# A change to a kernel

A Trainium2 kernel in Tile for eight cores. Each change is traced through the code before it is run; then its result is given, and at the end why.

## The inputs

From the reference program:

~~~python
kernel_name = 'mk_perceiver_d1_seqx_r4_761e1c'
~~~

The reference program's inputs, by name, type and shape, before any split over the cores:

~~~text
x: bfloat16 [2, 256, 256]
ctx_1024: bfloat16 [2, 4096, 256]
L0_xattn_w_q: bfloat16 [256, 256]
L0_xattn_w_kv: bfloat16 [256, 32]
L0_xattn_w_concat: bfloat16 [256, 256]
L0_attn_W_qkv: bfloat16 [256, 3072]
L0_attn_b_qkv: bfloat16 [3072]
L0_attn_W_out: bfloat16 [1024, 256]
L0_attn_b_out: bfloat16 [256]
L0_ffn_gate_w: bfloat16 [16, 256]
L0_ffn_gate_bias: bfloat16 [16]
L0_ffn_Wg: bfloat16 [16, 128, 256]
L0_ffn_Wu: bfloat16 [16, 128, 256]
L0_ffn_Wd: bfloat16 [16, 256, 128]
L0_ffn_Ws_g: bfloat16 [256, 256]
L0_ffn_Ws_u: bfloat16 [256, 256]
L0_ffn_Ws_d: bfloat16 [256, 256]
~~~

## The kernel

This version passes the check below. Parts that the changes do not touch are left out, as marked.

~~~python
import concourse.bass as bass
import concourse.tile as tile
from concourse import mybir
from concourse.masks import make_identity
BF = mybir.dt.bfloat16
F32 = mybir.dt.float32
ACT = mybir.ActivationFunctionType
ALU = mybir.AluOpType
AX = mybir.AxisListType
ET = mybir.EngineType
ALL = [list(range(8))]
R8 = ("core_a", "core_b", "hbm")
R4 = ("core_b", "hbm")
def input_shard_spec():
    return {
        "x": ("core_a", R4, None),
        "ctx_1024": ("core_a", R4, None),
        "L0_ffn_Wg": (R8, None, None),
        "L0_ffn_Wu": (R8, None, None),
        "L0_ffn_Wd": (R8, None, None),
        "L0_ffn_Ws_g": (R8, None),
        "L0_ffn_Ws_u": (R8, None),
        "L0_ffn_Ws_d": (R8, None),
    }
VW = 17
WG, WU, WD, WSG, WSU, WSD, WTOT = 0, 512, 1024, 1536, 1600, 1664, 1728
def kernel(tc, ins, outs):
    nc = tc.nc
    V, S, G, T, SP = nc.vector, nc.scalar, nc.gpsimd, nc.tensor, nc.sync
    mm = T.matmul
# ... lines 31 to 35 left out
    ):
        tiles = {}
        def tl(shape, dt, name):
            if name not in tiles:
                tiles[name] = cp.tile(shape, dt, name=name)
            return tiles[name]
        def bk(bank, name, dt=F32, n=1):
            return pp.tile([128, (512 if dt == F32 else 1024) * n], dt, offset=2048 * bank, name=name)
        x_in = tl([64, 256], BF, "x_in")
# ... lines 45 to 49 left out
        S.dma_start(out=ctx[:, 0:2, :], in_=csrc[:, 0:2, :])
        SP.dma_start(out=wkv[:], in_=ins["L0_xattn_w_kv"].rearrange("(c p) n -> p c n", p=128))
        S.dma_start(out=ctx[:, 2:4, :], in_=csrc[:, 2:4, :])
# ... lines 53 to 65 left out
        wc = tl([128, 2, 256], BF, "wc")
        wout = tl([128, 8, 256], BF, "wout")
        def kw(par, J):
            return (J // 2) * 4 + par * 2 + J % 2
        def late_loads():
            SP.dma_start(out=wqkv[:, :, 1024:2048], in_=wqs[:, :, 1024:2048])
            for hf in range(2):
                SP.dma_start(out=wc[64 * hf:64 * hf + 64], in_=ins["L0_xattn_w_concat"][128 * hf:128 * hf + 128].rearrange("(t p) n -> p t n", t=2))
            for s_ in range(2):
                for a_ in range(2):
                    SP.dma_start(out=wout[64 * s_:64 * s_ + 64, 4 * a_:4 * a_ + 4, :], in_=ins["L0_attn_W_out"].rearrange("(m s a d) n -> s a d m n", s=2, a=2, d=64)[s_, a_])
            SP.dma_start(out=wqkv[:, :, 0:1024], in_=wqs[:, :, 0:1024])
            SP.dma_start(out=wqkv[:, :, 2048:3072], in_=wqs[:, :, 2048:3072])
        bq = tl([128, 8], BF, "bq")
        bv = tl([128, 8], BF, "bv")
        bo = tl([1, 256], BF, "bo")
# ... lines 82 to 95 left out
        ident = tl([128, 128], BF, "ident")
# ... lines 97 to 100 left out
        G.affine_select(out=mask[:], in_=mask[:], compare_op=ALU.is_ge, fill=0.0, base=0, pattern=[[-16, 4]], channel_multiplier=1)
        G.affine_select(out=mask[:], in_=mask[:], compare_op=ALU.is_ge, fill=0.0, base=15, pattern=[[16, 4]], channel_multiplier=-1)
        pay = tl([128, 1024 + 8 * VW], BF, "pay")
        PA = 256 + 8 * VW
# ... lines 105 to 109 left out
        def kcol(ch):
            return ch * 128 if ch < 2 else PA + (ch - 2) * 128
        pv = pay[:, 256:PA].rearrange("p (c v) -> p c v", v=VW)
        G.memset(pv[:, :, 16:17], 1.0)
        onesm = tl([128, 128], BF, "onesm")
        G.memset(onesm[:], 1.0 / 256)
        ones1 = tl([1, 64], BF, "ones1")
# ... lines 117 to 131 left out
        g8 = tl([64, 8], F32, "g8")
        G.memset(g8[:], -1e30)
        def pe_warm(dst, n):
            for _ in range(n):
                mm(dst, lhsT=zer[:, 0:128], rhs=zer[:, 0:dst.shape[-1]], start=True, stop=True, skip_group_check=True)
# ... lines 137 to 145 left out
        G.tensor_tensor(out=rs[:], in0=ve[:], in1=mhalf[0:64, 0:1], op=ALU.pow)
# ... lines 147 to 150 left out
        ctxT = tl([128, 2, 1024], BF, "ctxT")
        def ctx_T(p, eng, bank):
            ps = bk(bank, f"cps{p}", BF)
            for k in range(2):
                for c in range(2):
                    T.transpose(ps[:, (c * 2 + k) * 128:(c * 2 + k + 1) * 128], ctx[:, 2 * p + k, c * 128:(c + 1) * 128], ident[:])
            eng(ctxT[:, :, p * 256:(p + 1) * 256], ps[:, 0:512].rearrange("p (c k) -> p c k", c=2))
        def ctx_K(p, eng, bank):
            ps = bk(bank, f"kps{p}")
            for c in range(2):
                mm(ps[0:64, 0:256], lhsT=wk8[:, c].rearrange("p a b -> p (a b)"), rhs=ctxT[:, c, p * 256:(p + 1) * 256], start=(c == 0), stop=(c == 1))
            eng(pay[0:64, kcol(2 * p):kcol(2 * p) + 256], ps[0:64, 0:256])
        vps_ = [None]
        def ctx_V(p):
            for ch in (2 * p, 2 * p + 1):
                for c in range(2):
                    mm(vps_[0][:, ch * 16:(ch + 1) * 16], lhsT=ctxT[:, c, ch * 128:(ch + 1) * 128], rhs=wkv[:, c, 16:32], start=(ch == 0 and c == 0), stop=(c == 1), skip_group_check=True)
        ctx_T(0, S.copy, 0)
        pe_warm(wz[:, 0:256], 1)
        ctx_T(1, S.copy, 1)
        tps = bk(5, "tps1", BF)
        for c in range(2):
            T.transpose(tps[:, c * 64:(c + 1) * 64], xn[:, c * 128:(c + 1) * 128], ident[0:64, 0:64])
        xnT = tl([128, 2, 64], BF, "xnT")
        V.tensor_copy(xnT[:].rearrange("p c f -> p (c f)"), tps[:, 0:128])
        pe_warm(wz[:, 0:256], 1)
        qps = bk(6, "qps")
        for ht in range(4):
# ... lines 179 to 181 left out
        for hf in range(2):
            V.tensor_tensor(
                out=Qbd[0:64, hf],
                in0=qps[0:64, hf * 128:(hf + 1) * 128].rearrange("p (o q) -> p o q", o=1).to_broadcast([64, 4, 128]),
                in1=mask[:].rearrange("p (b o) -> p b o", o=1).to_broadcast([64, 4, 128]), op=ALU.mult,
            )
        ko = [tl([128, PA], BF, f"koa{j}") for j in range(3)], [tl([128, 768], BF, f"kob{j}") for j in range(3)]
# ... lines 189 to 192 left out
        NIT = 32
        def kt(i, n=128):
            s_, ch = order[i]
            return pay[0:n, kcol(ch):kcol(ch) + 128] if s_ == 0 else (ko[0][s_ - 1][0:n, ch * 128:(ch + 1) * 128] if ch < 2 else ko[1][s_ - 1][0:n, (ch - 2) * 128:(ch - 1) * 128])
        def vt(i):
            s_, ch = order[i]
            return pv[:, ch, :] if s_ == 0 else ko[0][s_ - 1][:, 256 + ch * VW:256 + (ch + 1) * VW]
        sps, Pt = {}, {}
        units = [[(0, 0), (1, 0)], [(0, 1), (1, 1)]] + [[(c, 0), (c, 1)] for c in range(2, NIT)]
        def do_S(i):
            if i >= NIT:
                pe_warm(bk(6, f"wz{i}"), 2 if i == NIT else 1)
                return
            sps[i] = bk(2 * (i % 2), f"sps{i}", F32, 2)
            for u, (c, hf) in enumerate(units[i]):
                mm(sps[i][:, u * 512:(u + 1) * 512], lhsT=kt(c), rhs=Qbd[:, hf].rearrange("p a b -> p (a b)"), start=True, stop=True)
        def do_exp(i):
            Pt[i] = wp.tile([128, 1024], BF, name=f"P{i}", tag="P", bufs=7)
            S.activation(Pt[i][:], sps[i][:], ACT.Exp, scale=0.25)
        def ops_floor():
            mm(ops_[0][:, 0:8 * VW], lhsT=onesb[:], rhs=tinyx[:].rearrange("p a b -> p (a b)"), start=True, stop=False, skip_group_check=True)
        def do_PV(i):
            for u, (c, hf) in enumerate(units[i]):
                for rb in range(4):
                    j = hf * 4 + rb
                    mm(
                        ops_[0][:, j * VW:(j + 1) * VW], lhsT=Pt[i][:, (u * 4 + rb) * 128:(u * 4 + rb + 1) * 128], rhs=vt(c),
                        start=False, stop=(i == NIT - 1), skip_group_check=True,
                    )
        ctx_K(1, S.copy, 5)
# ... lines 223 to 239 left out
        tb = [0]
        def pt(name, dt=BF):
            tb[0] ^= 1
            return bk(5 + tb[0], name, dt)
        bg = {}
        def at(i):
            def deco(f):
                bg.setdefault(i, []).append(f)
                return f
            return deco
        every_a = tl([128, 8, PA], BF, "every_a")
        every_b = tl([64, 8, 768], BF, "every_b")
        def gather(dst, src, nm):
            with tc.collective(replica_groups=ALL, shared_outs=[dst], sems=1) as cc:
                n = cc.remote_dma_broadcast_einops(dst, src, remote_sem=cc.sems[0], repeat="R p f -> S p R f")
                cc.wait_inc(cc.sems[0], n, acquire=[dst])
        slots = {}
        @at(0)
        def _():
            with tc.collective(replica_groups=ALL, shared_outs=[every_a[:], every_b[:]], sems=2) as cc:
                n = cc.remote_dma_broadcast_einops(every_a[:], pay[:, 0:PA], remote_sem=cc.sems[0], repeat="R p f -> S p R f")
                m = cc.remote_dma_broadcast_einops(every_b[:], pay[0:64, PA:], remote_sem=cc.sems[1], repeat="R p f -> S p R f")
                G.memset(wqkv[0:1, 0, 1024:1026], 0.0)
                cc.wait_inc(cc.sems[0], n, acquire=[every_a[:]])
                cc.wait_inc(cc.sems[1], m, acquire=[every_b[:]])
            late_loads()
        @at(1)
        def _():
            pid = V.partition_id()
            for j in range(3):
                slots[j] = V.snap((pid // 4) * 4 + (pid + (j + 1)) % 4)
            slots["b"] = V.snap((pid // 4) * 4)
        def take(j, b):
            ev = every_b if b else every_a
            V.tensor_copy((ko[1][j][0:64] if b else ko[0][j][:]).rearrange("p (o f) -> p o f", o=1), ev[:, bass.ds(slots[j], 1), :])
# ... lines 275 to 279 left out
        def wtr(m, off):
            ps = pt(f"wps{m}")
            for e in range(2):
                for c in range(2):
                    k = e * 2 + c
                    T.transpose(ps[:, k * 128:(k + 1) * 128], wnat[:, m, e, c * 128:(c + 1) * 128] if m < 2 else wdn[:, e, c, :], ident[:])
            V.tensor_copy(wt[:, off:off + 512], ps[:, 0:512])
        at(6)(lambda: wtr(0, WG))
# ... lines 288 to 291 left out
        def _():
            ps = pt("wps3")
            for n in range(3):
                for c in range(2):
                    k = n * 2 + c
                    T.transpose(ps[:, k * 32:(k + 1) * 32], wsn[:, n, c * 128:(c + 1) * 128], ident[0:32, 0:32])
            V.tensor_copy(wt[:, WSG:WSG + 192], ps[:, 0:192])
            gather(wall[:], wt[:], "w")
            for m, off in ((0, WSG), (1, WSU)):
                for c in range(2):
                    G.tensor_copy(wsT[:, m, c, :].rearrange("p (r f) -> p r f", r=8), wall[:, :, off + c * 32:off + c * 32 + 32])
        wkT = tl([128, 8, 256], BF, "wkT")
        def wk_tr(J):
            ps = pt(f"wk{J}")
            for jj in range(2):
                j = J * 2 + jj
                for c in range(2):
                    T.transpose(ps[:, (jj * 2 + c) * 128:(jj * 2 + c + 1) * 128], wqkv[:, c, 1024 + j * 128:1024 + (j + 1) * 128], ident[:])
            V.tensor_scalar(out=wkT[:, 2 * J:2 * J + 2, :].rearrange("p a b -> p (a b)"), in0=ps[:, 0:512], scalar1=0.125, scalar2=None, op0=ALU.mult)
        for J in range(4):
            at(21 + 2 * J)(lambda J=J: wk_tr(J))
# ... lines 313 to 321 left out
        def _():
            V.tensor_scalar(out=xc[:], in0=x_in[:], scalar1=mv[:, 0:1], scalar2=None, op0=ALU.subtract)
            V.tensor_copy(xch[:], xc[:])
            V.tensor_tensor(out=xcl[:], in0=xc[:], in1=xch[:], op=ALU.subtract)
        bqx = tl([128, 8, 64], BF, "bqx")
        at(15)(lambda: V.tensor_copy(bqx[:], bq[:].rearrange("p (j o) -> p j o", o=1).to_broadcast([128, 8, 64])))
        @at(16)
        def _():
            V.reduce_sum(out=wmean[:, 0:2], in_=wc[:], axis=AX.X)
            V.tensor_scalar(out=wmean[:, 0:2], in0=wmean[:, 0:2], scalar1=1.0 / 256, scalar2=None, op0=ALU.mult)
            for t in range(2):
                V.tensor_scalar(out=wcc[:, t], in0=wc[:, t], scalar1=wmean[:, t:t + 1], scalar2=None, op0=ALU.subtract)
        def wo_mean(k4):
            V.reduce_sum(out=wmean[:, 2 + k4 * 4:6 + k4 * 4], in_=wout[:, 4 * k4:4 * k4 + 4], axis=AX.X)
            V.tensor_scalar(out=wmean[:, 2 + k4 * 4:6 + k4 * 4], in0=wmean[:, 2 + k4 * 4:6 + k4 * 4], scalar1=1.0 / 256, scalar2=None, op0=ALU.mult)
            for k in range(4 * k4, 4 * k4 + 4):
                V.tensor_scalar(out=woutc[:, k], in0=wout[:, k], scalar1=wmean[:, 2 + k:3 + k], scalar2=None, op0=ALU.subtract)
        at(17)(lambda: wo_mean(0))
        at(19)(lambda: wo_mean(1))
        acc = [None]
        gwT = tl([128, 2, 16], F32, "gwT")
        gb5 = tl([64, 16], F32, "gb5")
# ... lines 344 to 347 left out
        def _():
            V.reduce_sum(out=bmean[:], in_=bo[:], axis=AX.X)
            V.tensor_scalar(out=bmean[:], in0=bmean[:], scalar1=1.0 / 256, scalar2=None, op0=ALU.mult)
            V.tensor_scalar(out=boc[:], in0=bo[:], scalar1=bmean[:], scalar2=None, op0=ALU.subtract)
            V.tensor_copy(ident32[:], ident[0:64, 0:64])
            V.reduce_sum(out=gm1[:], in_=gw[:], axis=AX.X)
            V.tensor_scalar(out=gm1[:], in0=gm1[:], scalar1=1.0 / 256, scalar2=None, op0=ALU.mult)
            V.tensor_scalar(out=gwc[:], in0=gw[:], scalar1=gm1[:], scalar2=None, op0=ALU.subtract)
        def acc_start():
            acc[0] = bk(7, "acc")
            a = acc[0]
            for c in range(2):
                mm(a[:, c * 64:(c + 1) * 64], lhsT=xch[:, c * 128:(c + 1) * 128], rhs=ident[0:64, 0:64], start=(c == 0), stop=False, skip_group_check=True)
            for c in range(2):
                mm(a[:, c * 64:(c + 1) * 64], lhsT=xcl[:, c * 128:(c + 1) * 128], rhs=ident[0:64, 0:64], start=False, stop=False, skip_group_check=True)
            mm(a[0:64, 128:384], lhsT=ident[0:64, 0:64], rhs=x_in[:], start=False, stop=False, skip_group_check=True)
        def const_c(ks):
            for k in ks:
                for c in range(2):
                    mm(acc[0][:, c * 64:(c + 1) * 64], lhsT=woutc[:, k, c * 128:(c + 1) * 128], rhs=bv[:, k:k + 1].to_broadcast([128, 64]), start=False, stop=False, skip_group_check=True)
        def const_r(ks):
            for k in ks:
                mm(acc[0][:, 128:384], lhsT=bv[:, k:k + 1].to_broadcast([128, 128]), rhs=wout[:, k, :], start=False, stop=False, skip_group_check=True)
        @at(14)
        def _():
            ps = pt("gwp", F32)
            for c in range(2):
                T.transpose(ps[:, c * 16:(c + 1) * 16], gwc[:, c * 128:(c + 1) * 128], ident32[0:16, 0:16])
            mm(ps[0:64, 32:48], lhsT=ones1[:], rhs=gb[:], start=True, stop=True, skip_group_check=True)
            V.tensor_scalar(out=gwT[:].rearrange("p a b -> p (a b)"), in0=ps[:, 0:32], scalar1=0.5, scalar2=None, op0=ALU.mult)
            V.scalar_tensor_tensor(out=gb5[:], in0=idx[:], scalar=-2.0 ** -22, in1=ps[0:64, 32:48], op0=ALU.mult, op1=ALU.add)
            V.tensor_scalar(out=gb5[:], in0=gb5[:], scalar1=0.5, scalar2=None, op0=ALU.add)
        x1ps_ = [None]
        def x1_start():
            x1ps_[0] = bk(5, "x1ps")
            for c in range(2):
                mm(x1ps_[0][:, c * 64:(c + 1) * 64], lhsT=xch[:, c * 128:(c + 1) * 128], rhs=ident[0:64, 0:64], start=(c == 0), stop=False, skip_group_check=True)
        epsr = tl([1, 64], F32, "epsr")
        one_f = tl([1, 64], F32, "one_f")
        G.memset(epsr[:], 256e-5)
        G.memset(one_f[:], 1.0)
        for i in range(NIT):
            if i > 1:
                do_exp(i)
                do_S(i + 2)
            if i == 3:
                ops_floor()
            for k in ((), (), (), (0, 1), (2, 3), (4, 5))[i] if i < 6 else (i,):
                do_PV(k)
            for f in bg.get(i, ()):
                f()
        x3 = tl([64, 256], BF, "x3")
        okall = tl([128, 8, 8], BF, "okall")
        flag = tl([128, 1], mybir.dt.int32, "flag")
        negones = tl([8, 128], BF, "negones")
        G.memset(negones[:], -1.0)
        def true_max(ssb, Ps):
            id32 = tl([128, 128], F32, "id32")
            V.tensor_copy(id32[:], ident[:])
            mx = tl([128, 8], F32, "mx")
            for b in range(8):
                ps = bk(4 + b % 2, f"tmx{b}")
                for kc_ in range(2):
                    T.transpose(ps[:, kc_ * 128:(kc_ + 1) * 128], ssb[:, kc_, b * 128:(b + 1) * 128], id32[:])
                V.tensor_reduce(out=mx[:, b:b + 1], in_=ps[:, 0:256], op=ALU.max, axis=AX.X)
            mB = bk(0, "mB", F32, 2)
            for b in range(8):
                mm(mB[:, b * 128:(b + 1) * 128], lhsT=mx[:, b:b + 1].to_broadcast([128, 128]), rhs=id32[:], start=True, stop=True)
            for kc_ in range(2):
                V.tensor_tensor(out=ssb[:, kc_, :], in0=ssb[:, kc_, :], in1=mB[:], op=ALU.subtract)
                S.activation(Ps[:, kc_, :], ssb[:, kc_, :], ACT.Exp)
        def slow_cross():
            segs = [(pay[0:64, 0:256], pay[0:64, PA:PA + 768])] + [(ko[0][j][0:64, 0:256], ko[1][j][0:64, :]) for j in range(3)]
            mx4 = tl([128, 8, 4], F32, "mx4")
            for j in range(8):
                hf, rb = divmod(j, 4)
                for g4 in range(4):
# ... lines 425 to 427 left out
                    for lo, r in ((0, sa), (256, sb[:, 0:256]), (512, sb[:, 256:768])):
                        mm(ps[:, lo:lo + r.shape[-1]], lhsT=qb, rhs=r, start=True, stop=True, skip_group_check=True)
                    V.tensor_reduce(out=mx4[:, j, g4:g4 + 1], in_=ps[:], op=ALU.max, axis=AX.X)
            mxb = tl([128, 8], BF, "mxb")
            V.tensor_reduce(out=mxb[:], in_=mx4[:], op=ALU.max, axis=AX.X)
            mtp = bk(6, "mtp", BF)
            T.transpose(mtp[0:8, 0:128], mxb[:], ident[:])
            mT = tl([8, 128], BF, "mT")
            V.tensor_copy(mT[:], mtp[0:8, 0:128])
            maug = tl([8, 8, 128], BF, "maug")
            V.tensor_tensor(out=maug[:], in0=mT[:].rearrange("p (o q) -> p o q", o=1).to_broadcast([8, 8, 128]), in1=ident[0:8, 0:8].rearrange("p (j o) -> p j o", o=1).to_broadcast([8, 8, 128]), op=ALU.mult)
            mflat = maug[:].rearrange("p a b -> p (a b)")
            ops_[0] = bk(4, "ops2")
            ops_floor()
            for i in range(NIT):
# ... lines 443 to 447 left out
                P = wp.tile([128, 1024], BF, name=f"PS{i}", tag="P", bufs=7)
                S.activation(P[:], ps[:], ACT.Exp, scale=0.25)
                for j in range(8):
                    mm(ops_[0][:, j * VW:(j + 1) * VW], lhsT=P[:, j * 128:(j + 1) * 128], rhs=vt(i), start=False, stop=(i == NIT - 1), skip_group_check=True)
        def warm(n):
            for _ in range(n):
                mm(acc[0][:, 450:512], lhsT=zer[:, 0:128], rhs=zer[:, 0:62], start=False, stop=False, skip_group_check=True)
        def tail(slow):
            x1_start()
            x1ps = x1ps_[0]
            acc_start()
            a = acc[0]
            o3 = ops_[0][:, 0:8 * VW].rearrange("p (j v) -> p j v", v=VW)
            rdall = tl([128, 16, 1], F32, "rdall")
            rden = rdall[:, 0:8]
            V.reciprocal(rden, o3[:, :, 16:17])
            on = tl([128, 8, 16], BF, "on")
            V.tensor_tensor(out=on[:], in0=o3[:, :, 0:16], in1=rden.to_broadcast([128, 8, 16]), op=ALU.mult)
            ps = bk(6, "otp", BF)
            T.transpose(ps[:, 0:128], on[:].rearrange("p a b -> p (a b)"), ident[:])
            for c in range(2):
                mm(a[:, c * 64:(c + 1) * 64], lhsT=boc[:, c * 128:(c + 1) * 128], rhs=ones1[:], start=False, stop=False, skip_group_check=True)
            warm(8)
            oT = tl([128, 128], BF, "oT")
            V.tensor_copy(oT[:], ps[:, 0:128])
            for c in range(2):
                for t in range(2):
                    mm(x1ps[:, c * 64:(c + 1) * 64], lhsT=wcc[:, t, c * 128:(c + 1) * 128], rhs=oT[:, t * 64:(t + 1) * 64], start=False, stop=(t == 1), skip_group_check=True)
            x1T = tl([128, 2, 64], BF, "x1T")
            V.tensor_copy(x1T[:].rearrange("p a b -> p (a b)"), x1ps[:, 0:128])
# ... lines 478 to 485 left out
            gsc = tl([64, 64], F32, "gsc")
            V.scalar_tensor_tensor(out=gsc[:], in0=vps[0:64, 0:64], scalar=1.0 / 256, in1=ident32[:], op0=ALU.mult, op1=ALU.mult, accum_out=veb[:])
            rq = tl([64, 1], F32, "rq")
            G.tensor_tensor(out=rq[:], in0=veb[:], in1=mhalf[0:64, 0:1], op=ALU.pow)
# ... lines 490 to 497 left out
            rBp = bk(5, "rBp")
            mm(rBp[:, 0:64], lhsT=rq[:].to_broadcast([64, 128]), rhs=ident32[:], start=True, stop=True)
            for c in range(2):
                for t in range(2):
                    mm(a[:, c * 64:(c + 1) * 64], lhsT=wcc[:, t, c * 128:(c + 1) * 128], rhs=oT[:, t * 64:(t + 1) * 64], start=False, stop=False, skip_group_check=True)
            xT = tl([128, 2, 4, 64], BF, "xT")
            V.tensor_copy(xT[:].rearrange("p c r f -> p r c f"), ev2[:, bass.ds(slots["b"], 4), :].rearrange("p r (c f) -> p r c f", c=2))
            sqk = tl([128, 2, 4, 64], BF, "sqk")
            G.tensor_tensor(out=sqk[:], in0=xT[:], in1=xT[:], op=ALU.mult)
            QS = tl([128, 8, 64], BF, "QS")
            QR = tl([128, 8, 64], BF, "QR")
            for hf in range(2):
                sl = slice(4 * hf, 4 * hf + 4)
                V.tensor_tensor(out=QR[:, sl], in0=q2s[:, hf * 256:(hf + 1) * 256].rearrange("p (j q) -> p j q", j=4), in1=rBp[:, 0:64].rearrange("p (o q) -> p o q", o=1).to_broadcast([128, 4, 64]), op=ALU.mult)
            for hf in range(2):
                sl = slice(4 * hf, 4 * hf + 4)
                V.tensor_tensor(out=QS[:, sl], in0=QR[:, sl], in1=bqx[:, sl], op=ALU.add)
            def xk(c, kc_):
                return xT[:, c, 2 * kc_:2 * kc_ + 2, :].rearrange("p r f -> p (r f)")
            def v_mm(kc_, half, bank):
                vp = bk(bank, f"v{kc_}{half}")
                for c in range(2):
                    mm(vp[:], lhsT=xk(c, kc_), rhs=wqkv[:, c, 2048 + half * 512:2048 + (half + 1) * 512], start=(c == 0), stop=(c == 1))
                return vp
            def v_out(vp, kc_, half, act):
                o, i_ = vs[:, kc_, half * 8:(half + 1) * 8, 0:64], vp[:].rearrange("p (h d) -> p h d", d=64)
                if act:
                    S.activation(o, i_, ACT.Copy, scale=rk[:, kc_:kc_ + 1])
                else:
                    V.tensor_scalar(out=o, in0=i_, scalar1=rk[:, kc_:kc_ + 1], scalar2=None, op0=ALU.mult)
            vp00 = v_mm(0, 0, 6)
            vp01 = v_mm(0, 1, 4)
            gps = [[bk(0, "g00"), bk(1, "g01")], [bk(2, "g10"), bk(3, "g11")]]
            Gs = tl([128, 2, 1024], BF, "Gs")
            def g_mm(c):
                for j in range(8):
                    for hp in range(2):
                        mm(
                            gps[c][hp][:, j * 64:(j + 1) * 64],
                            lhsT=wkT[64 * hp:64 * hp + 64, j, c * 128:(c + 1) * 128],
                            rhs=QS[64 * hp:64 * hp + 64, j, :], start=True, stop=True, skip_group_check=True,
                        )
            g_mm(0)
            vkp = a[:, 448:450]
            for kc_ in range(2):
                for c in range(2):
                    mm(vkp[:, kc_:kc_ + 1], lhsT=sqk[:, c, 2 * kc_:2 * kc_ + 2, :].rearrange("p r f -> p (r f)"), rhs=onesm[:, 0:1], start=False, stop=(c == 1), skip_group_check=True)
            g_mm(1)
            vp10 = v_mm(1, 0, 5)
            vk = tl([128, 2], F32, "vk")
            rk = tl([128, 2], F32, "rk")
            S.copy(Gs[:, 0, 0:512], gps[0][0][:])
            V.tensor_copy(Gs[:, 0, 512:1024], gps[0][1][:])
            V.tensor_scalar(out=vk[:], in0=vkp[:, 0:2], scalar1=1e-5, scalar2=None, op0=ALU.add)
            G.tensor_tensor(out=rk[:], in0=vk[:], in1=mhalf[:, 0:2], op=ALU.pow)
            S.copy(Gs[:, 1, 0:512], gps[1][0][:])
            V.tensor_copy(Gs[:, 1, 512:1024], gps[1][1][:])
            Ps = tl([128, 2, 1024], BF, "Ps")
            ssb = tl([128, 2, 1024], F32, "ssb") if slow else None
            s2 = [bk(0, "s20", F32, 2), bk(2, "s21", F32, 2)]
            def s_mm(kc_, halves=(0, 1)):
                for c in range(2):
                    for half in halves:
                        mm(s2[kc_][:, half * 512:(half + 1) * 512], lhsT=xk(c, kc_), rhs=Gs[:, c, half * 512:(half + 1) * 512], start=(c == 0), stop=(c == 1))
            def s_out(kc_, cs=slice(0, 1024)):
                if slow:
                    S.activation(ssb[:, kc_, cs], s2[kc_][:, cs], ACT.Copy, scale=rk[:, kc_:kc_ + 1])
                else:
                    S.activation(Ps[:, kc_, cs], s2[kc_][:, cs], ACT.Exp, scale=rk[:, kc_:kc_ + 1], bias=m60[:])
            s_mm(0)
            v_out(vp00, 0, 0, False)
            v_out(vp01, 0, 1, False)
            s_out(0)
            s_mm(1, (0,))
            vp11 = v_mm(1, 1, 6)
            s_mm(1, (1,))
            s_out(1, slice(0, 512))
            s_out(1, slice(512, 1024))
            v_out(vp10, 1, 0, False)
            v_out(vp11, 1, 1, False)
            if slow:
                true_max(ssb, Ps)
            dsl = tl([1, 1], F32, "dsl")
            S.activation(dsl[:], g8[0:1, 0:1], ACT.Silu)
            o2 = tl([128, 8, 64], BF, "o2")
            rd2 = rdall[:, 8:16].rearrange("p (a j) o -> p a j o", a=2)
            o2T = tl([128, 4, 128], BF, "o2T")
            opt = [bk(0, "op0"), bk(1, "op1")]
            def pv2(aa, kc_):
                for jj in range(4):
                    for par in range(2):
                        col = jj * 65
                        pc = aa * 512 + (par * 4 + jj) * 64
                        mm(opt[aa][64 * par:64 * par + 64, col:col + 65], lhsT=Ps[:, kc_, pc:pc + 64], rhs=vs[:, kc_, 2 * (par * 4 + jj) + aa, :], start=False, stop=(kc_ == 1), skip_group_check=True)
            def o2_out(aa):
                opv = opt[aa][:, 0:260].rearrange("p (j v) -> p j v", v=65)
                V.reciprocal(rd2[:, aa], opv[:, :, 64:65])
                V.tensor_tensor(out=o2[:, 4 * aa:4 * aa + 4, :], in0=opv[:, :, 0:64], in1=rd2[:, aa].to_broadcast([128, 4, 64]), op=ALU.mult)
            def o2_T(aa, eng):
                ps = bk(2 + aa, f"o2t{aa}", BF)
                for J in range(2 * aa, 2 * aa + 2):
                    T.transpose(ps[:, (J % 2) * 128:(J % 2 + 1) * 128], o2[:, 2 * J:2 * J + 2, :].rearrange("p a b -> p (a b)"), ident[:])
                eng(o2T[:, 2 * aa:2 * aa + 2, :].rearrange("p a b -> p (a b)"), ps[:, 0:256])
            def o2_proj(aa):
                for J in range(2 * aa, 2 * aa + 2):
                    for par in range(2):
                        for c in range(2):
                            mm(a[:, c * 64:(c + 1) * 64], lhsT=woutc[:, kw(par, J), c * 128:(c + 1) * 128], rhs=o2T[:, J, par * 64:(par + 1) * 64], start=False, stop=(J == 3 and par == 1), skip_group_check=True)
            for aa in range(2):
                mm(opt[aa][:, 0:260], lhsT=onesb[:], rhs=tinys[:].rearrange("p a b -> p (a b)"), start=True, stop=False, skip_group_check=True)
                pv2(aa, 0)
            pv2(0, 1)
            o2_out(0)
            for t in range(2):
                mm(a[0:64, 128:384], lhsT=oT[:, t * 64:(t + 1) * 64], rhs=wc[:, t, :], start=False, stop=False, skip_group_check=True)
            mm(a[0:64, 128:384], lhsT=ones1[:], rhs=bo[:], start=False, stop=False, skip_group_check=True)
            pv2(1, 1)
            const_r((0, 1))
            o2_T(0, S.copy)
            o2_out(1)
            const_r((2, 3))
            o2_T(1, V.tensor_copy)
            o2_proj(0)
            const_r((4,))
            o2_proj(1)
            if not slow:
                ok1 = tl([128, 16], F32, "ok1")
                ok2 = tl([128, 16], F32, "ok2")
                okb = tl([128, 8], BF, "okb")
                rf = rdall[:].rearrange("p a b -> p (a b)")
                G.tensor_scalar(out=ok1[:], in0=rf, scalar1=1e-34, scalar2=None, op0=ALU.is_ge)
                G.tensor_scalar(out=ok2[:], in0=rf, scalar1=1e29, scalar2=None, op0=ALU.is_le)
                G.tensor_tensor(out=ok1[:], in0=ok1[:], in1=ok2[:], op=ALU.mult)
                G.tensor_tensor(out=okb[:], in0=ok1[:, 0:8], in1=ok1[:, 8:16], op=ALU.mult)
                gather(okall[:], okb[:], "ok")
            x2f = tl([128, 2, 64], F32, "x2f")
            x2b = tl([128, 2, 64], BF, "x2b")
            S.copy(x2b[:].rearrange("p a b -> p (a b)"), a[:, 0:128])
            V.tensor_copy(x2f[:].rearrange("p a b -> p (a b)"), a[:, 0:128])
            gq = [bk(0, "gq0"), bk(1, "gq1")]
            pe_warm(gq[0][:, 0:256], 3)
            lg = bk(2, "lg")
            var = bk(6, "var")
            mm(var[0:64, 0:64], lhsT=one_f[:], rhs=epsr[:], start=True, stop=False)
            for c in range(2):
                mm(var[0:64, 0:64], lhsT=x2b[:, c, :], rhs=x2b[:, c, :], start=False, stop=(c == 1))
            for c in range(2):
                mm(lg[0:64, 0:16], lhsT=x2f[:, c, :], rhs=gwT[:, c, :], start=(c == 0), stop=(c == 1))
            def rows(Js):
                for J in Js:
                    for par in range(2):
                        mm(a[0:64, 128:384], lhsT=o2T[:, J, par * 64:(par + 1) * 64], rhs=wout[:, kw(par, J), :], start=False, stop=(J == 3 and par == 1), skip_group_check=True)
            rows((0, 1))
            const_r((5, 6))
            ve2 = tl([64, 1], F32, "ve2")
            V.scalar_tensor_tensor(out=gsc[:], in0=var[0:64, 0:64], scalar=1.0 / 256, in1=ident32[:], op0=ALU.mult, op1=ALU.mult, accum_out=ve2[:])
            r2 = tl([64, 1], F32, "r2")
            G.tensor_tensor(out=r2[:], in0=ve2[:], in1=mhalf[0:64, 0:1], op=ALU.pow)
            th = tl([64, 16], F32, "th")
            S.activation(th[:], lg[0:64, 0:16], ACT.Tanh, scale=r2[:])
            r2B = bk(3, "r2B")
            mm(r2B[:, 0:64], lhsT=r2[:].to_broadcast([64, 128]), rhs=ident32[:], start=True, stop=True)
            if not slow:
                mm(a[:, 384:448], lhsT=onesm[:], rhs=okall[:].rearrange("p a b -> p (a b)"), start=False, stop=True, skip_group_check=True)
                oks = tl([128, 64], BF, "oks")
                okm = tl([128, 1], F32, "okm")
                S.activation(oks[:], a[:, 384:448], ACT.Copy, accum_out=okm[:])
                G.tensor_scalar(out=flag[:], in0=okm[:], scalar1=32.0 - 1.0 / 512, scalar2=None, op0=ALU.is_lt)
            r2p = tl([64, 1], F32, "r2p")
            G.tensor_scalar(out=r2p[:], in0=r2[:], scalar1=1.0, scalar2=None, op0=ALU.add)
            x2T = tl([128, 2, 64], BF, "x2T")
            V.tensor_tensor(out=x2T[:], in0=x2f[:], in1=r2B[:, 0:64].rearrange("p (o q) -> p o q", o=1).to_broadcast([128, 2, 64]), op=ALU.mult)
            sfc = tl([64, 16], F32, "sfc")
            V.scalar_tensor_tensor(out=sfc[:], in0=th[:], scalar=0.5, in1=gb5[:], op0=ALU.mult, op1=ALU.add)
            s4 = sfc[:].rearrange("p (g e) -> p g e", e=4)
            pr = tl([64, 4, 6], F32, "pr")
            V.tensor_tensor(out=pr[:, :, 0:2], in0=s4[:, :, 0:2], in1=s4[:, :, 2:4], op=ALU.add)
            V.tensor_tensor(out=pr[:, :, 2:5], in0=s4[:, :, 0:3], in1=s4[:, :, 1:4], op=ALU.add)
            V.tensor_tensor(out=pr[:, :, 5:6], in0=s4[:, :, 0:1], in1=s4[:, :, 3:4], op=ALU.add)
            sc = tl([64, 16], F32, "sc")
            V.tensor_scalar(out=sc[:], in0=th[:], scalar1=0.5, scalar2=0.5, op0=ALU.mult, op1=ALU.add)
            V.tensor_reduce(out=g8[:, 0:4], in_=pr[:], op=ALU.max, axis=AX.X)
            gm = tl([64, 8], F32, "gm")
            V.max(out=gm[:], in_=g8[:])
            pen = tl([64, 4], F32, "pen")
            V.tensor_scalar(out=pen[:], in0=g8[:, 0:4], scalar1=gm[:, 1:2], scalar2=-1e30, op0=ALU.is_lt, op1=ALU.mult)
            msk = tl([64, 16], F32, "msk")
            V.tensor_tensor(out=msk[:].rearrange("p (g e) -> p g e", e=4), in0=s4, in1=pen[:].rearrange("p (g o) -> p g o", o=1).to_broadcast([64, 4, 4]), op=ALU.add)
            em = tl([64, 8], F32, "em")
            V.max(out=em[:], in_=msk[:])
            cw = tl([64, 16], F32, "cw")
            sm = tl([64, 1], F32, "sm")
            V.scalar_tensor_tensor(out=cw[:], in0=msk[:], scalar=em[:, 3:4], in1=sc[:], op0=ALU.is_ge, op1=ALU.mult, accum_out=sm[:])
            V.tensor_scalar(out=sm[:], in0=sm[:], scalar1=1e-20, scalar2=None, op0=ALU.add)
            V.reciprocal(sm[:], sm[:])
            cwb = tl([64, 16], BF, "cwb")
            V.tensor_scalar(out=cwb[:], in0=cw[:], scalar1=sm[:], scalar2=2.5, op0=ALU.mult, op1=ALU.mult)
            sg = tl([128, 1152], BF, "sg")
            uu = tl([128, 1152], BF, "uu")
            gu = tl([128, 1024], BF, "gu")
            hh = tl([128, 1152], BF, "hh")
            shp = bk(6, "shp")
            uq = [bk(4, "uq0"), bk(5, "uq1")]
            def proj(e):
                for m, off in ((0, WG), (1, WU)):
                    if e < 16:
                        dst = (gq, uq)[m][e // 8][:, (e % 8) * 64:(e % 8 + 1) * 64]
                    else:
                        dst = shp[:, m * 128 + (e - 16) * 64:m * 128 + (e - 15) * 64]
                    for c in range(2):
                        o = off + (e % 2) * 256 + c * 128
                        lt = wall[:, e // 2, o:o + 128] if e < 16 else wsT[:, m, c, (e - 16) * 128:(e - 15) * 128]
                        mm(dst, lhsT=lt, rhs=x2T[:, c, :], start=(c == 0), stop=(c == 1))
            ORD = (0, 2, 1, 3)
            for q4 in ORD:
                for e in range(4 * q4, 4 * q4 + 4):
                    proj(e)
                cs = slice(q4 * 256, (q4 + 1) * 256)
                ls = slice((q4 % 2) * 256, (q4 % 2 + 1) * 256)
                S.activation(sg[:, cs], gq[q4 // 2][:, ls], ACT.Silu)
                S.copy(uu[:, cs], uq[q4 // 2][:, ls])
            cwp = [bk(2, "cwp0"), bk(3, "cwp1")]
            for e in range(16):
                mm(cwp[e // 8][:, (e % 8) * 64:(e % 8 + 1) * 64], lhsT=cwb[:, e:e + 1].to_broadcast([64, 128]), rhs=ident[0:64, 0:64], start=True, stop=True)
            rows((2, 3))
            const_r((7,))
            proj(16)
            proj(17)
            S.activation(sg[:, 1024:1152], shp[:, 0:128], ACT.Silu)
            S.copy(uu[:, 1024:1152], shp[:, 128:256])
            x2 = tl([64, 256], F32, "x2")
            xsum = tl([64, 1], F32, "xsum")
            S.activation(x2[:], a[0:64, 128:384], ACT.Copy, accum_out=xsum[:])
            mr = tl([64, 1], F32, "mr")
            G.tensor_scalar(out=mr[:], in0=xsum[:], scalar1=-1.0 / 256, scalar2=r2[:], op0=ALU.mult, op1=ALU.mult)
            x2s = tl([64, 256], F32, "x2s")
            S.activation(x2s[:], x2[:], ACT.Identity, scale=r2p[:], bias=mr[:])
            yp = bk(6, "yp")
            k = 0
            def down(e):
                nonlocal k
                if e < 16:
                    rt = wall[:, e // 2, WD + (e % 2) * 256:WD + (e % 2) * 256 + 256]
                else:
                    rt = wall[:, :, WSD + (e - 16) * 32:WSD + (e - 16) * 32 + 32]
                mm(yp[0:64, 0:256], lhsT=hh[:, e * 64:(e + 1) * 64], rhs=rt, start=(k == 0), stop=(k == 17))
                k += 1
            def gated(q4):
                cs = slice(q4 * 256, (q4 + 1) * 256)
                V.tensor_tensor(out=gu[:, cs], in0=sg[:, cs], in1=uu[:, cs], op=ALU.mult)
            def weighted(q4):
                cs = slice(q4 * 256, (q4 + 1) * 256)
                V.tensor_tensor(out=hh[:, cs], in0=gu[:, cs], in1=cwp[q4 // 2][:, (q4 % 2) * 256:(q4 % 2 + 1) * 256], op=ALU.mult)
                for e in range(4 * q4, 4 * q4 + 4):
                    down(e)
# ... lines 753 to 756 left out
            weighted(ORD[1])
            V.tensor_tensor(out=hh[:, 1024:1152], in0=sg[:, 1024:1152], in1=uu[:, 1024:1152], op=ALU.mult)
            weighted(ORD[2])
            down(16)
            down(17)
            weighted(ORD[3])
            if not slow:
                bad = nc.values_load(flag[0:1, 0:1], engines=(ET.PE, ET.Activation, ET.DVE, ET.Pool), min_val=0, max_val=1, skip_runtime_bounds_check_because="a comparison result, 0 or 1")
            V.tensor_tensor(out=x3[:], in0=yp[0:64, 0:256], in1=x2s[:], op=ALU.add)
            return None if slow else bad
        bad = tail(False)
# ... lines 768 to 774 left out
~~~

## The check

Each version is built for the chip and then run in the instruction-level simulator with its race detector on. The run must end, and the outputs must be finite and agree with the reference within bounds. A version can fail by a data race, a semaphore race, a deadlock, NaN or inf, wrong values, a read of memory that it has not written, or a refusal by the build. The simulator fills memory that was never written with NaN and refuses most reads of bytes that still belong to an earlier tile. Tile gives a tile its slot at its first write; tiles of one tag take their slots in the order in which the code first writes them, while other ready work may be reordered; a deadlock over slots is found when the kernel is built.

## Change 1, to the kernel above

~~~diff
--- before.py
+++ after.py
@@ -360,14 +360,17 @@
                 mm(a[:, c * 64:(c + 1) * 64], lhsT=xch[:, c * 128:(c + 1) * 128], rhs=ident[0:64, 0:64], start=(c == 0), stop=False, skip_group_check=True)
             for c in range(2):
                 mm(a[:, c * 64:(c + 1) * 64], lhsT=xcl[:, c * 128:(c + 1) * 128], rhs=ident[0:64, 0:64], start=False, stop=False, skip_group_check=True)
-            mm(a[0:64, 128:384], lhsT=ident[0:64, 0:64], rhs=x_in[:], start=False, stop=False, skip_group_check=True)
         def const_c(ks):
             for k in ks:
                 for c in range(2):
                     mm(acc[0][:, c * 64:(c + 1) * 64], lhsT=woutc[:, k, c * 128:(c + 1) * 128], rhs=bv[:, k:k + 1].to_broadcast([128, 64]), start=False, stop=False, skip_group_check=True)
+        rowb = [None]
+        def rows_start():
+            rowb[0] = bk(6, "rowb")
+            mm(rowb[0][0:64, 0:256], lhsT=ident[0:64, 0:64], rhs=x_in[:], start=True, stop=False, skip_group_check=True)
         def const_r(ks):
             for k in ks:
-                mm(acc[0][:, 128:384], lhsT=bv[:, k:k + 1].to_broadcast([128, 128]), rhs=wout[:, k, :], start=False, stop=False, skip_group_check=True)
+                mm(rowb[0][0:64, 0:256], lhsT=bv[:, k:k + 1].to_broadcast([128, 64]), rhs=wout[:, k, :], start=False, stop=False, skip_group_check=True)
         @at(14)
         def _():
             ps = pt("gwp", F32)
@@ -398,7 +401,7 @@
                 f()
         x3 = tl([64, 256], BF, "x3")
         okall = tl([128, 8, 8], BF, "okall")
-        flag = tl([128, 1], mybir.dt.int32, "flag")
+        flag = tl([64, 1], mybir.dt.int32, "flag")
         negones = tl([8, 128], BF, "negones")
         G.memset(negones[:], -1.0)
         def true_max(ssb, Ps):
@@ -514,9 +517,10 @@
                 V.tensor_tensor(out=QS[:, sl], in0=QR[:, sl], in1=bqx[:, sl], op=ALU.add)
             def xk(c, kc_):
                 return xT[:, c, 2 * kc_:2 * kc_ + 2, :].rearrange("p r f -> p (r f)")
-            def v_mm(kc_, half, bank):
-                vp = bk(bank, f"v{kc_}{half}")
-                for c in range(2):
+            def v_mm(kc_, half, bank, cs=(0, 1), vp=None):
+                if vp is None:
+                    vp = bk(bank, f"v{kc_}{half}")
+                for c in cs:
                     mm(vp[:], lhsT=xk(c, kc_), rhs=wqkv[:, c, 2048 + half * 512:2048 + (half + 1) * 512], start=(c == 0), stop=(c == 1))
                 return vp
             def v_out(vp, kc_, half, act):
@@ -543,7 +547,7 @@
                 for c in range(2):
                     mm(vkp[:, kc_:kc_ + 1], lhsT=sqk[:, c, 2 * kc_:2 * kc_ + 2, :].rearrange("p r f -> p (r f)"), rhs=onesm[:, 0:1], start=False, stop=(c == 1), skip_group_check=True)
             g_mm(1)
-            vp10 = v_mm(1, 0, 5)
+            vp10 = v_mm(1, 0, 5, (0,))
             vk = tl([128, 2], F32, "vk")
             rk = tl([128, 2], F32, "rk")
             S.copy(Gs[:, 0, 0:512], gps[0][0][:])
@@ -569,6 +573,7 @@
             v_out(vp01, 0, 1, False)
             s_out(0)
             s_mm(1, (0,))
+            v_mm(1, 0, 5, (1,), vp10)
             vp11 = v_mm(1, 1, 6)
             s_mm(1, (1,))
             s_out(1, slice(0, 512))
@@ -577,8 +582,6 @@
             v_out(vp11, 1, 1, False)
             if slow:
                 true_max(ssb, Ps)
-            dsl = tl([1, 1], F32, "dsl")
-            S.activation(dsl[:], g8[0:1, 0:1], ACT.Silu)
             o2 = tl([128, 8, 64], BF, "o2")
             rd2 = rdall[:, 8:16].rearrange("p (a j) o -> p a j o", a=2)
             o2T = tl([128, 4, 128], BF, "o2T")
@@ -603,23 +606,29 @@
                     for par in range(2):
                         for c in range(2):
                             mm(a[:, c * 64:(c + 1) * 64], lhsT=woutc[:, kw(par, J), c * 128:(c + 1) * 128], rhs=o2T[:, J, par * 64:(par + 1) * 64], start=False, stop=(J == 3 and par == 1), skip_group_check=True)
+            def rows(Js):
+                for J in Js:
+                    for par in range(2):
+                        mm(rowb[0][0:64, 0:256], lhsT=o2T[:, J, par * 64:(par + 1) * 64], rhs=wout[:, kw(par, J), :], start=False, stop=(J == 3 and par == 1), skip_group_check=True)
             for aa in range(2):
                 mm(opt[aa][:, 0:260], lhsT=onesb[:], rhs=tinys[:].rearrange("p a b -> p (a b)"), start=True, stop=False, skip_group_check=True)
                 pv2(aa, 0)
+            rows_start()
             pv2(0, 1)
             o2_out(0)
             for t in range(2):
-                mm(a[0:64, 128:384], lhsT=oT[:, t * 64:(t + 1) * 64], rhs=wc[:, t, :], start=False, stop=False, skip_group_check=True)
-            mm(a[0:64, 128:384], lhsT=ones1[:], rhs=bo[:], start=False, stop=False, skip_group_check=True)
+                mm(rowb[0][0:64, 0:256], lhsT=oT[:, t * 64:(t + 1) * 64], rhs=wc[:, t, :], start=False, stop=False, skip_group_check=True)
             pv2(1, 1)
-            const_r((0, 1))
             o2_T(0, S.copy)
             o2_out(1)
-            const_r((2, 3))
+            dsl = tl([1, 1], F32, "dsl")
+            S.activation(dsl[:], g8[0:1, 0:1], ACT.Silu)
+            const_r((0, 1, 2))
+            o2_proj(0)
             o2_T(1, V.tensor_copy)
-            o2_proj(0)
-            const_r((4,))
+            const_r((3, 4, 5))
             o2_proj(1)
+            rows((0, 1))
             if not slow:
                 ok1 = tl([128, 16], F32, "ok1")
                 ok2 = tl([128, 16], F32, "ok2")
@@ -635,33 +644,29 @@
             S.copy(x2b[:].rearrange("p a b -> p (a b)"), a[:, 0:128])
             V.tensor_copy(x2f[:].rearrange("p a b -> p (a b)"), a[:, 0:128])
             gq = [bk(0, "gq0"), bk(1, "gq1")]
-            pe_warm(gq[0][:, 0:256], 3)
             lg = bk(2, "lg")
-            var = bk(6, "var")
+            var = bk(3, "var")
             mm(var[0:64, 0:64], lhsT=one_f[:], rhs=epsr[:], start=True, stop=False)
             for c in range(2):
                 mm(var[0:64, 0:64], lhsT=x2b[:, c, :], rhs=x2b[:, c, :], start=False, stop=(c == 1))
             for c in range(2):
                 mm(lg[0:64, 0:16], lhsT=x2f[:, c, :], rhs=gwT[:, c, :], start=(c == 0), stop=(c == 1))
-            def rows(Js):
-                for J in Js:
-                    for par in range(2):
-                        mm(a[0:64, 128:384], lhsT=o2T[:, J, par * 64:(par + 1) * 64], rhs=wout[:, kw(par, J), :], start=False, stop=(J == 3 and par == 1), skip_group_check=True)
-            rows((0, 1))
-            const_r((5, 6))
+            mm(rowb[0][0:64, 0:256], lhsT=ones1[:], rhs=bo[:], start=False, stop=False, skip_group_check=True)
+            const_r((6, 7))
+            rows((2, 3))
             ve2 = tl([64, 1], F32, "ve2")
             V.scalar_tensor_tensor(out=gsc[:], in0=var[0:64, 0:64], scalar=1.0 / 256, in1=ident32[:], op0=ALU.mult, op1=ALU.mult, accum_out=ve2[:])
             r2 = tl([64, 1], F32, "r2")
             G.tensor_tensor(out=r2[:], in0=ve2[:], in1=mhalf[0:64, 0:1], op=ALU.pow)
             th = tl([64, 16], F32, "th")
             S.activation(th[:], lg[0:64, 0:16], ACT.Tanh, scale=r2[:])
-            r2B = bk(3, "r2B")
+            r2B = bk(7, "r2B")
             mm(r2B[:, 0:64], lhsT=r2[:].to_broadcast([64, 128]), rhs=ident32[:], start=True, stop=True)
             if not slow:
-                mm(a[:, 384:448], lhsT=onesm[:], rhs=okall[:].rearrange("p a b -> p (a b)"), start=False, stop=True, skip_group_check=True)
-                oks = tl([128, 64], BF, "oks")
-                okm = tl([128, 1], F32, "okm")
-                S.activation(oks[:], a[:, 384:448], ACT.Copy, accum_out=okm[:])
+                mm(rowb[0][0:64, 256:320], lhsT=onesm[:, 0:64], rhs=okall[:].rearrange("p a b -> p (a b)"), start=False, stop=True, skip_group_check=True)
+                oks = tl([64, 64], BF, "oks")
+                okm = tl([64, 1], F32, "okm")
+                S.activation(oks[:], rowb[0][0:64, 256:320], ACT.Copy, accum_out=okm[:])
                 G.tensor_scalar(out=flag[:], in0=okm[:], scalar1=32.0 - 1.0 / 512, scalar2=None, op0=ALU.is_lt)
             r2p = tl([64, 1], F32, "r2p")
             G.tensor_scalar(out=r2p[:], in0=r2[:], scalar1=1.0, scalar2=None, op0=ALU.add)
@@ -692,11 +697,18 @@
             V.reciprocal(sm[:], sm[:])
             cwb = tl([64, 16], BF, "cwb")
             V.tensor_scalar(out=cwb[:], in0=cw[:], scalar1=sm[:], scalar2=2.5, op0=ALU.mult, op1=ALU.mult)
+            x2 = tl([64, 256], F32, "x2")
+            xsum = tl([64, 1], F32, "xsum")
+            S.activation(x2[:], rowb[0][0:64, 0:256], ACT.Copy, accum_out=xsum[:])
+            mr = tl([64, 1], F32, "mr")
+            G.tensor_scalar(out=mr[:], in0=xsum[:], scalar1=-1.0 / 256, scalar2=r2[:], op0=ALU.mult, op1=ALU.mult)
+            x2s = tl([64, 256], F32, "x2s")
+            G.tensor_scalar(out=x2s[:], in0=x2[:], scalar1=r2p[:], scalar2=mr[:], op0=ALU.mult, op1=ALU.add)
             sg = tl([128, 1152], BF, "sg")
             uu = tl([128, 1152], BF, "uu")
             gu = tl([128, 1024], BF, "gu")
             hh = tl([128, 1152], BF, "hh")
-            shp = bk(6, "shp")
+            shp = bk(7, "shp")
             uq = [bk(4, "uq0"), bk(5, "uq1")]
             def proj(e):
                 for m, off in ((0, WG), (1, WU)):
@@ -719,20 +731,11 @@
             cwp = [bk(2, "cwp0"), bk(3, "cwp1")]
             for e in range(16):
                 mm(cwp[e // 8][:, (e % 8) * 64:(e % 8 + 1) * 64], lhsT=cwb[:, e:e + 1].to_broadcast([64, 128]), rhs=ident[0:64, 0:64], start=True, stop=True)
-            rows((2, 3))
-            const_r((7,))
             proj(16)
             proj(17)
             S.activation(sg[:, 1024:1152], shp[:, 0:128], ACT.Silu)
             S.copy(uu[:, 1024:1152], shp[:, 128:256])
-            x2 = tl([64, 256], F32, "x2")
-            xsum = tl([64, 1], F32, "xsum")
-            S.activation(x2[:], a[0:64, 128:384], ACT.Copy, accum_out=xsum[:])
-            mr = tl([64, 1], F32, "mr")
-            G.tensor_scalar(out=mr[:], in0=xsum[:], scalar1=-1.0 / 256, scalar2=r2[:], op0=ALU.mult, op1=ALU.mult)
-            x2s = tl([64, 256], F32, "x2s")
-            S.activation(x2s[:], x2[:], ACT.Identity, scale=r2p[:], bias=mr[:])
-            yp = bk(6, "yp")
+            yp = bk(0, "yp")
             k = 0
             def down(e):
                 nonlocal k
~~~

### Trace

1. Diff inventory, in order.
 - `acc_start` loses the `x_in` matmul. New `rows_start` opens tile `rowb` in bank 6. `const_r` writes `rowb[0:64, 0:256]` on 64 partitions.
 - `flag` becomes [64, 1].
 - `v_mm` gains `cs` and `vp`. `vp10` (bank 5) has its c=0 part at the old place and its c=1 part after `s_mm(1, (0,))`.
 - `dsl` moves to after `o2_out(1)`.
 - `rows` moves up and targets `rowb`; the `wc`, `bo`, `const_r` and `rows` calls are reordered.
 - `pe_warm(gq[0]...)` goes. `var` moves from bank 6 to 3, `r2B` from 3 to 7, `shp` from 6 to 7, `yp` from 6 to 0.
 - The ok sum moves to `rowb[0:64, 256:320]`; `oks` and `okm` have 64 partitions.
 - `x2`, `xsum`, `mr`, `x2s` move up; `x2s` runs on GpSimd.

2. Does the row sum still contain every term once? Old terms: `x_in`; `wc` for t=0,1; `bo`; `const_r` 0..7; `rows` J=0..3. New order: `rows_start` (`x_in`), `wc` for two t, `const_r((0, 1, 2))`, `const_r((3, 4, 5))`, `rows((0, 1))`, `bo`, `const_r((6, 7))`, `rows((2, 3))`. That is 1 + 2 + 8 + 8 + 1 matmuls, where the 8 rows are 4 J by 2 par. Nothing is missing or doubled. Shapes: `ones1` is [1, 64] and `bo` [1, 256], giving 64 by 256; `bv[...]` broadcast to [128, 64] against `wout[:, k, :]` also gives 64 by 256.

3. Written-bits of bank 6. `rows_start` has `start=True`, K=64, M=64, so it clears bits over the whole 2 KiB bank on quadrants 0 and 1, as the Trainium skill states on its PSUM page. It then overwrites columns 0..255 and sets their bits. Every later row matmul names partitions 0..63 and adds. The ok matmul on columns 256..319 has `start=False`; the bits there are clear, so it overwrites. Do stale values of `vp11` survive there? No: cleared bits mean overwrite, and only those 64 columns are read. No other `start=True` targets bank 6 until after `rowb`. The sums are sound.

4. Who held bank 6 before `rowb`? In `tail` the printed allocations are `otp`, `vp00`, `vp11`. `vp11` is read by `v_out(vp11, 1, 1, False)`, written in the code before the `pv2(aa, 0)` loop and therefore before `rows_start()`. `rowb`'s first write waits for that VectorE read. Can this wait form a cycle? The read needs `rk` and the `vp11` matmuls, both earlier in program order and independent of `rowb`. `v_out` precedes `o2_out` on VectorE, so nothing behind `rows_start` is needed by it.

5. The split `vp10`. First call: `cs=(0,)`, new tile in bank 5, `start=True, stop=False`. Intervening matmuls are `s_mm(0)` in banks 0 and 1 and `s_mm(1, (0,))` in bank 2. The second call, `v_mm(1, 0, 5, (1,), vp10)`, has `start=False, stop=True` on the same tile. Does anything clear bank 5 between? The previous owner `rBp` is read by the `QR` multiplies before the first call, and no printed allocation of bank 5 falls in between. Is an open group beside another a concern for the group check? `s_mm` itself opens half 0 and half 1 in two banks before closing either, so groups open together in distinct banks already occur. `v_out(vp10, ...)` comes after both parts. It reads a full sum.

6. Attention output order. `o2_proj(0)` reads `o2T[:, 0:2]`, written by `o2_T(0, S.copy)` just before. `o2_T(1)` reads `o2` from `o2_out(1)`. `o2_proj(1)` follows and carries the final stop at J=3, par=1. `rows((0, 1))` reads J=0,1 and `rows((2, 3))` reads J=2,3, all after both copies. `dsl` reads `g8[0:1, 0:1]`, which holds the -1e30 memset in the fast pass; the values rewritten by the reduction come later, as before.

7. Bank 7: `r2B` replaces `acc` while names `a` and `acc[0]` still exist. Is there a later use of `a`? After the `x2b` and `x2f` copies of `a[:, 0:128]`, the old accesses were `rows`, `const_r`, the ok matmul, the `oks` read and the `x2` read; all five now name `rowb`. `vkp` is read by `vk` much earlier. So `acc` is released after the two copies, and `r2B` (whose `r2` needs `var`, which needs `x2b`) follows. `warm` also touches `acc[0]`; printed calls precede this point, and lines 753 to 756 are left out, so a call there cannot be judged.

8. `shp` in bank 7 follows `r2B`, whose only printed reader is the `x2T` multiply, earlier in code. `proj(16)` reads `x2T`, so it is behind that read anyway. Each of its four column slices does c=0 then c=1 back to back, and a later slice's clear touches bits only, not finished data.

9. Banks 3 and 0. `var` follows `o2t1`, read by `o2_T(1, V.tensor_copy)`. `cwp1` in bank 3 then follows `var`, read by the `ve2` instruction. `yp` in bank 0 follows `gq0`, read by the two `Silu` activations for q4=0 and q4=1; both lie inside the ORD loop (0, 2, 1, 3), before any `down`. `down` starts with k=0 and stops at k=17: 18 calls, 16 experts plus 2 shared. Removing `pe_warm` removes three discarded writes; `proj(0)` starts its own group and waits for `op0`'s readers itself.

10. The ok path: `onesm[:, 0:64]` is 1/256, summed over 128 partitions of ones gives 0.5; 64 columns give 32. The threshold 32 - 1/512 keeps its meaning, since one failing entry lowers the sum by 1/256. `values_load` reads `flag[0:1, 0:1]`, inside [64, 1]. In the slow pass this block is skipped.

11. `x2s` on GpSimd: `x2` [64, 256] F32 in SBUF, `r2p` and `mr` [64, 1] F32 in SBUF, so no PSUM operand reaches GpSimd. It computes x2·(r2+1) + mr, equal to the old Identity form. `x2` on ScalarE reads PSUM after `rows((2, 3))`; `mr` follows `xsum` and `r2`; `r2p` is written earlier. The Trainium skill's GPSIMD page warns that consecutive Pool instructions do not order different cores; here every operand lies on the same partitions as the output, and Tile supplies the semaphores for the tile dependencies.

12. Can the earlier `x2` hang? ScalarE's `oks` waits for the ok matmul, which waits for the gather; the gather's send reads `okb`, computed from `rdall`, available before. PE's `proj` also follows the ok matmul, with no edge back. The slow pass calls `rows_start()` again, making a new `rowb` in bank 6 after its own `vp11`; slow_cross is partly left out, yet its printed bank 6 tile `mtp` is read before `tail(True)` could begin.

13. Weighing. No fault was found. The riskiest new access is `r2B` over `acc` in bank 7; it is closed by `S.activation(x2[:], rowb[0][0:64, 0:256], ...)` and the `oks` read, which leave `a` without a later printed reader. The ok columns of bank 6 are next, closed by the whole-bank clear in `rows_start`. The forecast is a pass, with a residue for the left-out lines.

Verdict before the run: it passes the check (chance of passing: 87 in 100).

### Result

The version passed the check.

## Why change 1 passed

A near version read memory that it had not written, or went out of bounds:

~~~text
concourse.bass_interp.WorkerFailure: Worker process crashed during simulation: 1 (exit code 1), 2 (exit code 1), 3 (exit code 1), 4 (exit code 1), 5 (exit code 1), 6 (exit code 1)
Worker 1 raised RuntimeError: Attempt to read data for psum tensor rowb_1055 (id: 75) accessed memory that's potentially conflicting with
- v11_1024 (line 43, id: 72)
(The other workers' errors are in this exception's `raised`, and on stderr.)
~~~

From that version to this one:

~~~diff
--- before.py
+++ after.py
@@ -402,5 +402,5 @@
         x3 = tl([64, 256], BF, "x3")
         okall = tl([128, 8, 8], BF, "okall")
-        flag = tl([128, 1], mybir.dt.int32, "flag")
+        flag = tl([64, 1], mybir.dt.int32, "flag")
         negones = tl([8, 128], BF, "negones")
         G.memset(negones[:], -1.0)
@@ -664,8 +664,8 @@
             mm(r2B[:, 0:64], lhsT=r2[:].to_broadcast([64, 128]), rhs=ident32[:], start=True, stop=True)
             if not slow:
-                mm(rowb[0][:, 256:320], lhsT=onesm[:], rhs=okall[:].rearrange("p a b -> p (a b)"), start=False, stop=True, skip_group_check=True)
-                oks = tl([128, 64], BF, "oks")
-                okm = tl([128, 1], F32, "okm")
-                S.activation(oks[:], rowb[0][:, 256:320], ACT.Copy, accum_out=okm[:])
+                mm(rowb[0][0:64, 256:320], lhsT=onesm[:, 0:64], rhs=okall[:].rearrange("p a b -> p (a b)"), start=False, stop=True, skip_group_check=True)
+                oks = tl([64, 64], BF, "oks")
+                okm = tl([64, 1], F32, "okm")
+                S.activation(oks[:], rowb[0][0:64, 256:320], ACT.Copy, accum_out=okm[:])
                 G.tensor_scalar(out=flag[:], in0=okm[:], scalar1=32.0 - 1.0 / 512, scalar2=None, op0=ALU.is_lt)
             r2p = tl([64, 1], F32, "r2p")
~~~

The easiest place to break was the ok sum, moved from `acc` into the new bank 6 tile `rowb`. `rows_start` writes `rowb[0][0:64, 0:256]` with `start=True`; by the PSUM page of the Trainium skill that clears written-bits over the whole 2 KiB bank, but only on the 32-partition quadrants written, here partitions 0 to 63. In the passing version the ok matmul has `lhsT=onesm[:, 0:64]` and output `rowb[0][0:64, 256:320]`, so with `start=False` it meets cleared bits and overwrites, and the `oks` read covers the same 64 partitions.

The near version wrote and read `rowb[0][:, 256:320]` on 128 partitions. No `start=True` of `rowb` reached partitions 64 to 127, which still belonged to `v11`, the bank's previous tile. The message names that pair: a read of `rowb` conflicting with `v11`. The reading access is likely the accumulating matmul or the `oks` activation; the message does not say which. `oks`, `okm` and `flag` shrink to 64 partitions along with it.

In the starting kernel the 128-partition ok sum was safe because `acc_start` opens bank 7 with `a[:, c * 64:(c + 1) * 64]` and `start=(c == 0)` on all 128 partitions.

On a chip. No chip run of this version is shown, and a pass in the simulator leaves that open.

The trace in hindsight. The forecast was right. Step 3 decided it: the clear covers "quadrants 0 and 1", and the ok matmul's bits are clear there; step 10 recounts 128/256 = 0.5 and 64 × 0.5 = 32 correctly. Step 3 did not say what a 128-partition ok matmul would meet, which is the near version's fault.

Step 7's "`vkp` is read by `vk` much earlier. So `acc` is released after the two copies" holds for the printed lines; the run reported no fault from the unseen ones. Step 7 and step 12 rested partly on left-out lines, marked as such. No number fails a recount: 20 row matmuls, 18 `down` calls, of which the printed lines show 14 and the left-out lines must hold the four of `weighted(ORD[0])`.

To carry over. When an accumulation with `start=False` moves to another PSUM bank, check that the bank's opening `start=True` matmul covers every partition quadrant the moved matmul and its reader touch.
